# A change to a kernel

A Trainium2 kernel in raw Bass. Each change is traced through the code before it is run; then its result is given, and at the end why.

## The inputs

From the reference program:

~~~python
kernel_name = 'mk_xattn_ffn_d1_seqx_r8_e2d1ea'
~~~

The reference program's inputs, by name, type and shape:

~~~text
x: float32 [4, 256, 128]
ctx_768: float32 [4, 1601, 96]
L0_xattn_Wq: float32 [128, 512]
L0_xattn_Wk: float32 [96, 512]
L0_xattn_Wv: float32 [96, 512]
L0_xattn_Wo: float32 [512, 128]
L0_xattn_bo: float32 [128]
L0_ffn_router_w: float32 [128, 8]
L0_ffn_router_b: float32 [8]
L0_ffn_sw1: float32 [128, 256]
L0_ffn_sb1: float32 [256]
L0_ffn_sw2: float32 [256, 128]
L0_ffn_sb2: float32 [128]
L0_ffn_rw1: float32 [8, 128, 256]
L0_ffn_rb1: float32 [8, 256]
L0_ffn_rw2: float32 [8, 256, 128]
L0_ffn_rb2: float32 [8, 128]
~~~

## The kernel

This version passes the check below. Parts that the changes do not touch are left out, as marked.

~~~python
from contextlib import ExitStack
import concourse.bass as bass
from concourse import mybir
P = 128
WARM = 21
REST_1 = 3
TOP = 2
LAG = 3
SLOTS = 7
ALU = mybir.AluOpType
ACT = mybir.ActivationFunctionType
F32 = mybir.dt.float32
F32R = mybir.dt.float32r
AX = mybir.AxisListType
LN_EPS = 1e-5
def key_units(chunks):
    return [list(range(c, min(c + 2, chunks))) for c in range(0, chunks, 2)]
def plan(batches, pairs, chunks, heads_per_pair, tiles, blocks, halves, experts):
    n_units = len(key_units(chunks))
    order = [(b, p) for b in range(batches) for p in range(pairs)]
    n_order = len(order)
    maxima = [[("ring", ("max", b, p, i, t, k)) for k in range(blocks) for t in range(tiles)
               for i in range(heads_per_pair)] for b, p in order]
    couples = [maxima[0][i:i + heads_per_pair] for i in range(0, len(maxima[0]), heads_per_pair)]
    def keys(n):
        if n >= n_order:
            return []
        b, p = order[n]
        return [("ring", ("k", b, p, 0)), ("ring", ("q", b, p))] + [("ring", ("k", b, p, k)) for k in range(1, blocks)]
    first, second = keys(0), keys(1)
    v0 = [("v0", c) for c in range(chunks)]
    pieces = [sum(couples[i:i + 2], []) for i in range(0, len(couples), 2)]
    out = first[:2] + [("wv", 0)] + first[2:3] + [("ctx0", 3)] + pieces[0] + first[3:4] + v0[:2] + pieces[1]
    out += first[4:] + v0[2:4] + [("m", 0)] + pieces[2] + v0[4:6] + pieces[3]
    out += [("shift", order[0])] + [("stats", t) for t in range(1, batches)]
    rest = v0[6:]
    out += rest[:2]
    for i, x in enumerate(second):
        out += [x] + rest[2 + i:3 + i]
    out += rest[2 + len(second):]
    for n, (b, p) in enumerate(order):
        ahead = maxima[n + 1] if n + 1 < n_order else []
        out += ahead[:3]
        for u in range(n_units):
            out.append(("scores", (b, p, u)))
            out += ahead[2 * u + 3:2 * u + 5]
            if n == n_order - 1 and u == 1:
                out.append(("spread", order[n - 1]))
            if u == 2 and p == 2 and b:
                out.append(("norm", b - 1))
        if ahead:
            out.append(("shift", order[n + 1]))
        vs = [("ring", ("v", b, c)) for c in range(chunks)] if p == 0 and b else []
        projections = keys(n + 2)
        if 0 < n < n_order - 1:
            out.append(("spread", order[n - 1]))
        if vs:
            for i, x in enumerate(projections or vs[:1]):
                out += ([x] if projections else []) + vs[2 * i:2 * i + 2]
            out += vs[2 * len(projections or vs[:1]):]
        else:
            out += projections
        if n == 0:
            out += [("normal", t) for t in range(1, batches)]
        if n == 1:
            out += [("ring", ("xn", 0)), ("ring", ("xn", 1))]
        if b and p == 1:
            out += [("ring", ("y", b - 1)), ("roots", b - 1)]
        if p == 1 and b + 1 < batches:
            out += [("ctx", (b + 1, k)) for k in range(blocks)]
        half, full = b * halves // batches - 1, b and b % (batches // halves) == 0
        if b:
            out += [("ring", ("xt", b - 1))] * (p == 2)
            if full and p == 3:
                out += [("ring", ("router", half)), ("exp", half)]
            if b - 1 and (b - 1) % (batches // halves) == 0:
                out += [("rank", half)] * (p == 0) + [("ring", ("wrow", half))] * (p == 2)
        if n == n_order - 2:
            out += [("w2", e) for e in range(experts)]
        out += [("w1", k) for k, at in enumerate((0, 2, 3)) if n == at]
        out.append(("add", (b, p)))
        out += [("values", (b, p, u, j)) for u, unit in enumerate(key_units(chunks)) for j in range(len(unit))]
        out.append(("sums", (b, p)))
        if n == n_order - 2:
            out += [("w2_low", e) for e in range(experts)]
    return out
def expert_order(half, experts):
    return [experts] + list(range(experts)) if half == 0 else list(range(experts)) + [experts]
def plan_experts(experts, chunks, halves, last_pair):
    b = last_pair[0]
    last = halves - 1
    per = (experts + 1) * chunks
    parts = [(None,)] * last + [(0, 1)]
    amid = {0: [("spread", last_pair)], 1: [("ring", ("y", b))],
            6: [("ring", ("router", last)), ("exp", last)]}
    behind = {2: [("roots", b)], 3: [("norm", b)], 6: [("rank", last)], 7: [("ring", ("wrow", last))]}
    out, n, waiting, weighted = [], 0, [], []
    for h in range(halves):
        for turn, e in enumerate(expert_order(h, experts)):
            new = list(range(n, n + chunks))
            out += [("first", i) for i in new]
            if (h, turn) == (0, 5):
                out.append(("ring", ("xt", b)))
            out += [("weigh", i) for i in new if e < experts]
            if h == 0:
                out += amid.get(turn, [])
            out += [("split", i) for i in weighted]
            weighted = new
            waiting.append(new)
            if len(waiting) > LAG:
                out += [("second", (i, part)) for i in waiting.pop(0) for part in parts[i // per]]
            if h and turn == LAG - 1:
                out.append(("out", (h - 1, None)))
            if h and turn == LAG:
                out.append(("ring", ("back", h - 1, None)))
# ... lines 116 to 126 left out
def build(nc, x, ctxT, Wq, Wk, Wv, Wo, bo, router_w, router_b, sw1, sb1, sw2, sb2, rw1, rb1, rw2, rb2, out):
    B, S, D = x.shape
    C, L = ctxT.shape[1:]
    INNER = Wv.shape[1]
    E, _, H = rw1.shape
    DH = 64
    HEADS = INNER // DH
    PAIRS = HEADS // 2
    T = S // P
    NT = B * T
    FULL = L // P
    REST = L - FULL * P
    CH = FULL + 1
    UNITS = key_units(CH)
    NU = len(UNITS)
    BLOCKS = 4
    BW = -(-L // BLOCKS)
    BW += BW % 2
    SCALE = float(DH) ** -0.5
    NE = E + 1
    HK = H // P
    HALF = 512
    NHALF = B * S // HALF
    TH = HALF // P
    SPREAD_GROUPS = [[range(0, 4), range(4, E)]] + [[range(0, 1), range(1, 4), range(4, E)]] * (NHALF - 1)
    W1_PARTS = (slice(0, PAIRS - 1), slice(PAIRS - 1, PAIRS + 1), slice(PAIRS + 1, NE))
    WLO, W3, W4 = 32, 64, 96
    assert D == P and 2 * DH == P and 0 < REST <= W4
    steps = plan(B, PAIRS, CH, 2, T, BLOCKS, NHALF, NE) + plan_experts(E, HK, NHALF, (B - 1, PAIRS - 1))
    ring_list = [w for kind, w in steps if kind == "ring"]
    ring_no = {w: k for k, w in enumerate(ring_list)}
    sorts = [[w for w in ring_list if w[0] == name] for name in ("v", "back")]
    sorts.append([w for w in ring_list if w[0] not in ("v", "back")])
    nth = {w: k for some in sorts for k, w in enumerate(some)}
    O_BANK = 7
    kinds = [kind for kind, _ in steps]
    ring_banks, ring_last, held, early_last = [], [], {}, {}
    for n, (kind, w) in enumerate(steps):
        if kind == "ring":
            k = len(ring_banks)
            lowest = 2 if n < kinds.index("scores") else 4 if n < kinds.index("first") else 5
            if n > kinds.index("scores") and not early_last:
                early_last.update(held)
            if w[0] == "k" and n > kinds.index("scores"):
                last = (w[1] * PAIRS + w[2] - 1) * NU - 1
                ring_banks.append(2 * ((last - (w[3] < 2)) % 2) + w[3] % 2)
                ring_last.append(None)
                continue
            bank = min(range(lowest, O_BANK), key=lambda i: held.get(i, -1))
            ring_banks.append(bank)
            ring_last.append(held.get(bank))
            held[bank] = k
    LAST_OF_4 = max(k for k, bank in enumerate(ring_banks) if bank == 4)
    hi_no = {w: i for i, w in enumerate(w for w in ring_list if w[0] in ("k", "q"))}
    def quarter(i):
        return slice(i * BW, min((i + 1) * BW, L))
    def unit_no(b, p, u):
        return (b * PAIRS + p) * NU + u
    with ExitStack() as ctx:
        def sb(name, shape, dt=F32):
            return ctx.enter_context(nc.sbuf_tensor(name, shape, dt))
        def sem(name):
            return ctx.enter_context(nc.semaphore(name))
        ident = sb("ident", [P, P])
        x_sb = sb("x_sb", [P, NT, D])
        x1 = x_sb
        xn = sb("xn", [P, NT, D])
        stats = sb("stats", [P, NT, 6])
# ... lines 195 to 207 left out
        KQ = 2 * L + 4 * S
# ... lines 209 to 213 left out
        wv_hi = sb("wv_hi", [C, INNER], F32R)
        wv_lo = sb("wv_lo", [C, INNER], F32R)
        w_all = sb("w_all", [P, 2, 2, INNER], F32R)
        (wq_hi, wq_lo), (wk_hi, wk_lo) = ((w_all[0:rows, 0, i], w_all[0:rows, 1, i]) for i, rows in ((0, D), (1, C)))
        ones_r = sb("ones_r", [P, P], F32R)
        shift_rows = sb("shift_rows", [P, 2, S], F32R)
        wo_sb = sb("wo_sb", [P, PAIRS, D])
        maxes = sb("maxes", [P, 2, 2 * T, BLOCKS])
        neg_row = sb("neg_row", [P, 2, 2 * T], F32R)
        probs = sb("probs", [P, SLOTS, 2, 2 * S])
        wv_sb = probs[0:C, SLOTS - 1, 0, :]
        work = sb("work", [P, 2, 2 * PAIRS * S])
        psum_keys = work[:, 0, :].rearrange("p (a b c) -> p a b c", a=2, b=2)
        ones = sb("ones", [P, DH])
        rden = sb("rden", [P, 2, T])
        inverse = sb("inverse", [P, S])
        repeated = sb("repeated", [P, T, 2, DH])
        oT = work[:, 1, :].rearrange("p (a b c) -> p a b c", a=2, b=PAIRS)
        bo_sb = sb("bo_sb", [P, D])
        bias_rows = sb("bias_rows", [NE * HK, P])
        biasT = sb("biasT", [P, NE * HK])
        turned = sb("turned", [P, 1])
        w1_sb = work[:].rearrange("p a b -> p (a b)")[:, 4 * PAIRS * S - NE * H:].rearrange("p (e h) -> p e h", e=NE)
        w1_hi = sb("w1_hi", [D, NE, H], F32R)
        w1_lo = sb("w1_lo", [D, NE, H], F32R)
        w2_hi = sb("w2_hi", [P, NE, HK, D], F32R)
        w2_sb = raw[:].rearrange("p (e k d) -> p e k d", e=NE, k=HK)
        rw_sb = sb("rw_sb", [D, E])
        rw_hi = sb("rw_hi", [D, E], F32R)
        rw_lo = sb("rw_lo", [D, E], F32R)
        rb_sb = sb("rb_sb", [P, E])
# ... lines 245 to 260 left out
        HID = (B * PAIRS * NU - NU) % SLOTS
        hid = probs[:, HID:HID + 2].rearrange("p a b c -> p (a b) c")
        HIDW = (HID + 2) % SLOTS
        hid_w = probs[:, HIDW:HIDW + 4].rearrange("p a b c -> p (a b) c")
        SPLITS = KQ // HALF
        hid_hi, hid_lo = (t[:, 0:SPLITS * HALF].rearrange("p (n c) -> p n c", c=HALF) for t in (kq_hi, kq_lo))
        def w2_lo(e):
            per = L // (HK * D)
            t = (ctxT_hi_all, ctxT_lo_all)[e // per]
            return t[:, B % 2, e % per * HK * D:(e % per + 1) * HK * D].rearrange("p (k d) -> p k d", k=HK)
        ps = ctx.enter_context(nc.psum_tensor("ps", [P, 8, 512], F32))
        def score_banks(n):
            return ps[:, 2 * (n % 2):2 * (n % 2) + 2, :]
        def ring(k):
            return ps[:, ring_banks[k], :]
        lexp_bank, chosen_bank = (ps[:, O_BANK, i * TH * E:(i + 1) * TH * E].rearrange("p (t e) -> p t e", e=E)
                                  for i in range(2))
        def routing(w):
            return (lexp_bank, chosen_bank) if w == NHALF - 1 else (lexp[:], chosen[:])
        o_bank = ps[:, O_BANK, 0:S]
        sums_bank = ps[:, O_BANK, S:2 * S]
        HID_BANKS = (0, 1, 2, 4)
        HB = len(HID_BANKS)
        def hid_bank(n):
            return ps[:, HID_BANKS[n % HB], :]
        def spread_weights(h, e):
            if h == 0 and e < 4:
                return raw[:, e * HALF:(e + 1) * HALF]
            return v_sb[:, 4 + e if h else e - 4, :]
        def spread_group(h, e):
            return [group for group in SPREAD_GROUPS[h] if e in group][0]
        def out_bank(h, part):
            return ps[:, 3, :] if part is None else ps[:, (O_BANK, 3)[part], 0:S]
        def tokens(h, part):
            return slice(h * HALF, (h + 1) * HALF) if part is None else slice(h * HALF + part * S, h * HALF + part * S + S)
        ctx_hi_ready, ctx_lo_ready = sem("ctx_hi_ready"), sem("ctx_lo_ready")
        wv_hi_ready, w2_hi_ready = sem("wv_hi_ready"), sem("w2_hi_ready")
        kq_hi_ready, rden_ready = sem("kq_hi_ready"), sem("rden_ready")
        wrow_zero = sem("wrow_zero")
        v_taken = sem("v_taken")
        s_ctx0, s_wqk1 = [sem(f"loaded_ctx0_{i}") for i in range(BLOCKS)], sem("loaded_wqk1")
        s_wqk, s_x0, s_x, s_wv = sem("loaded_wqk"), sem("loaded_x0"), sem("loaded_x"), sem("loaded_wv")
        s_ctx = [sem(f"loaded_ctx{b}") for b in range(B)]
        s_wo, s_bias, s_w1, s_w2 = sem("loaded_wo"), sem("loaded_bias"), sem("loaded_w1"), sem("loaded_w2")
        s_shift = [sem(f"shifted_{pair}") for pair in range(B * PAIRS)]
        s_rw, s_b2, s_bo = sem("loaded_router"), sem("loaded_b2"), sem("loaded_bo")
        bo_added, b2_split = sem("bo_added"), sem("b2_split")
        pool_done = sem("pool_done")
        consts_ready = sem("consts_ready")
        w_split, w1_split = sem("w_split"), sem("w1_split")
        rstd_ready = sem("rstd_ready")
        var_ready = sem("var_ready")
        dve_done = sem("dve_done")
        setup_filled = sem("setup_filled")
        setup_taken = sem("setup_taken")
        xn0_ready, xn_ready = sem("xn0_ready"), sem("xn_ready")
        s_bias_turned = sem("bias_turned")
        ring_filled = sem("ring_filled")
        ring_taken = sem("ring_taken")
        sums_filled, sums_taken = sem("sums_filled"), sem("sums_taken")
        spread_filled, inverse_ready = sem("spread_filled"), sem("inverse_ready")
        repeated_ready = sem("repeated_ready")
        max_ready = sem("max_ready")
        scores_ready = sem("scores_ready")
        probs_ready = sem("probs_ready")
        values_done = sem("values_done")
        summed = sem("summed")
        v0_filled, v0_taken = sem("v0_filled"), sem("v0_taken")
        first_ready = sem("first_ready")
        w0_hi_ready, w0_ready, wq0_ready = sem("w0_hi_ready"), sem("w0_ready"), sem("wq0_ready")
        w_rest_hi_ready, w_rest_ready = sem("w_rest_hi_ready"), sem("w_rest_ready")
        logit_ready, lexp_ready, w_ready = sem("logit_ready"), sem("lexp_ready"), sem("w_ready")
        h_ready, hid_ready, hidw_ready = sem("h_ready"), sem("hid_ready"), sem("hidw_ready")
        hid_hi_ready, hid_lo_ready = sem("hid_hi_ready"), sem("hid_lo_ready")
        w2_split = sem("w2_split")
        w_rows_ready, s_rows = sem("w_rows_ready"), [sem(f"kept_rows_{h}") for h in range(NHALF)]
        rows_dram = nc.dram_tensor("weight_rows", (NHALF, E, HALF), F32, kind="Internal").ap()
# ... lines 338 to 341 left out
        def sums_done(b, p):
            return sums_taken, b * PAIRS + p + 1
        def taken(w):
            if w[0] == "v":
                return v_taken, nth[w] + 1
            if w[0] == "back":
                return out_ready, nth[w] + 1
            return ring_taken, nth[w] + 1
        def twice(rows):
            return rows.rearrange("p t (a r) -> p t a r", r=W3)
        def activations(n):
            return hid[:, n % 4, :] if items[n][1] == E else hid_w[:, n % 8, :]
        def key_parts(w):
            pair, k = w[1] * PAIRS + w[2], ring_no[w]
            if w[0] == "q":
                return q_hi[:, pair % 4, :], q_lo[:, pair % 4, :], ring(k)[:, 0:S]
            cs = quarter(w[3])
            first = cs.start - min(cs.start, L - BW)
            return k_hi[:, pair % 2, cs], k_lo[:, pair % 2, cs], ring(k)[:, first:first + cs.stop - cs.start]
        block = ctx.enter_context(nc.Block())
        items = [(h, e, k) for h in range(NHALF) for e in expert_order(h, E) for k in range(HK)]
        NI = len(items)
        LAST_LO = NI - 2 * HK
# ... lines 365 to 368 left out
        LAST_UNIT = B * PAIRS * NU
        LAST_PAIR = (B - 1, PAIRS - 1)
        HID_UNITS = LAST_UNIT - NU + 2
        HID_SUMS = (B * PAIRS - 1) * (NU - 1) + HID_UNITS - (LAST_UNIT - NU) - 1
        assert HID + 2 <= SLOTS and HIDW + 4 <= SLOTS and (HID_UNITS - 1) % SLOTS == HID + 1
        def adds(pair, u):
            return "dve" if u >= NU - 2 or pair == B * PAIRS - 1 else "pool"
# ... lines 376 to 395 left out
        def _(sp):
            xv = x_sb[:].rearrange("p (b j) d -> p b (j d)", j=T)
            xd = x.rearrange("b (p j) d -> p b (j d)", j=T)
            def spread_rows(h, i):
                group = SPREAD_GROUPS[h][i]
                for e in group:
                    sp.dma_start(spread_weights(h, e), rows_dram[h][e:e + 1, :].to_broadcast([P, HALF])
                                 ).then_inc(s_spread[h, group], 16)
            def keep_rows(h):
                sp.wait_ge(w_rows_ready, h + 1)
                sp.dma_start(rows_dram[h], w_rows).then_inc(s_rows[h], 16)
                sp.wait_ge(s_rows[h], 16)
            def load_ctx(b):
                if b:
                    sp.wait_ge(ctx_lo_ready, BLOCKS * b)
                for i in range(1 if b else BLOCKS):
                    cs = slice(0, L) if b else quarter(i)
                    sp.dma_start(ctx_raw[:, cs], ctxT[b][:, cs]).then_inc(s_ctx[b] if b else s_ctx0[i], 16)
            sp.dma_start(xv[:, 0:1], xd[:, 0:1]).then_inc(s_x0, 16)
            sp.dma_start(wk_sb[:, 0:P], Wk[:, 0:P]).then_inc(s_wqk, 16)
# ... lines 416 to 437 left out
            for kind, w in steps:
# ... lines 439 to 454 left out
                if kind == "scores" and w == (B - 2, 2, 0):
                    sp.wait_ge(ctx_lo_ready, BLOCKS * B)
                    sp.dma_start(w2_sb[:, 0:E], rw2.rearrange("e (k p) d -> p e k d", p=P)).then_inc(s_w2, 16)
                    sp.dma_start(w2_sb[:, E], sw2.rearrange("(k p) d -> p k d", p=P)).then_inc(s_w2, 16)
# ... lines 459 to 479 left out
        def _(pool):
            g = nc.gpsimd
            done = [0]
            def own(ins):
                done[0] += 1
                ins.then_inc(pool_done, 1)
            def then_own(ins):
                own(ins)
                pool.wait_ge(pool_done, done[0])
            def inverse_roots(tiles, round_no):
                pool.wait_ge(var_ready, round_no)
                if round_no == 1:
                    g.tensor_tensor(rstd[:, tiles], veps[:, tiles], neg_half[:, tiles], ALU.pow).then_inc(rstd_ready, 1)
                    return
                then_own(g.tensor_scalar(veps[:, tiles], mv[:, tiles, 1], LN_EPS, None, ALU.add))
                then_own(g.tensor_tensor(rstd[:, tiles], veps[:, tiles], neg_half[:, tiles], ALU.pow))
                then_own(g.tensor_tensor(shift[:, tiles], mv[:, tiles, 0], rstd[:, tiles], ALU.mult))
                g.tensor_scalar(shift[:, tiles], shift[:, tiles], -1.0, None, ALU.mult).then_inc(rstd_ready, 1)
            own(g.memset(ones[:], 1.0))
            own(g.memset(neg_half[:], -0.5))
# ... lines 500 to 506 left out
            def low_part(b, i):
                pool.wait_ge(ctx_hi_ready, BLOCKS * b + i + 1)
                cs = quarter(i)
                g.tensor_tensor(ctxT_lo[:, b % 2, cs], ctx_raw[:, cs], ctxT_hi[0:C, b % 2, cs].bitcast(F32),
                                ALU.subtract).then_inc(ctx_lo_ready, 1)
# ... lines 512 to 536 left out
            def added(b, p):
                pool.wait_ge(summed, (b * PAIRS + p + 1) * (NU - 1))
# ... lines 539 to 585 left out
        def _(act):
            def high_part(b, i):
                act.wait_ge(s_ctx[b] if b else s_ctx0[i], 16)
                if b >= 2:
                    act.wait_ge(scores_ready, unit_no(b - 1, 0, 0))
                cs = quarter(i)
                nc.scalar.copy(ctxT_hi[0:C, b % 2, cs], ctx_raw[:, cs]).then_inc(ctx_hi_ready, 1)
            def normal(src, tiles, round_no):
                act.wait_ge(rstd_ready, round_no)
                for t in tiles:
                    ins = nc.scalar.activation(xn[:, t, :], src[:, t, :], ACT.Identity, bias=shift[:, t:t + 1],
                                               scale=rstd[:, t:t + 1])
                ins.then_inc(xn_ready, 1)
            act.wait_ge(s_wqk, 32)
            nc.scalar.copy(wk_hi[:, 0:P], wk_sb[:, 0:P]).then_inc(w0_hi_ready, 1)
            nc.scalar.copy(wq_hi[:, 0:P], wq_sb[:, 0:P]).then_inc(w0_hi_ready, 1)
            for i in range(2):
                high_part(0, i)
            act.wait_ge(setup_filled, 1)
            nc.scalar.copy(xnT_hi[:, 0:S], ps[:, 7, 0:S]).then_inc(first_ready, 1)
            high_part(0, 2)
            for kind, w in steps:
                if kind == "m":
                    act.wait_ge(s_wqk1, 32)
                    nc.scalar.copy(wk_hi[:, P:INNER], wk_sb[:, P:INNER])
                    nc.scalar.copy(wq_hi[:, P:INNER], wq_sb[:, P:INNER]).then_inc(w_rest_hi_ready, 1)
                elif kind == "ctx0":
                    high_part(0, w)
                elif kind == "wv":
                    act.wait_ge(s_wv, 16)
                    nc.scalar.copy(wv_hi[:], wv_sb).then_inc(wv_hi_ready, 1)
                elif kind == "ring" and w[0] in ("k", "q"):
                    act.wait_ge(ring_filled, ring_no[w] + 1)
                    hi, _, src = key_parts(w)
                    nc.scalar.copy(hi, src).then_inc(kq_hi_ready, 1)
                elif kind == "ctx":
                    high_part(*w)
                elif kind == "sums":
                    pair = w[0] * PAIRS + w[1]
                    act.wait_ge(rden_ready, pair + 1)
                    if pair:
                        act.wait_ge(spread_filled, pair)
                    nc.scalar.copy(repeated[:], rden[:].rearrange("p h t -> p t h").unsqueeze(3)
                                   .to_broadcast([P, T, 2, DH])).then_inc(repeated_ready, 1)
                elif kind == "spread":
                    pair = w[0] * PAIRS + w[1]
                    act.wait_ge(spread_filled, pair + 1)
                    if pair:
                        act.wait_ge(sums_taken, pair)
                    nc.scalar.copy(inverse[:], sums_bank).then_inc(inverse_ready, 1)
                elif kind == "normal":
                    normal(x_sb, range(w * T, w * T + T), 2)
                elif kind == "norm":
                    if w == 0:
                        act.wait_ge(*taken(("xn", 1)))
                    normal(x1, range(w * T, (w + 1) * T), w + 3)
                elif kind == "ring" and w[0] == "v":
                    b, c = w[1:]
                    rows = P if c < FULL else REST
                    act.wait_ge(ring_filled, ring_no[w] + 1)
                    act.wait_ge(values_done, unit_no(b - 1, PAIRS - 1, c // 2) + 1)
                    nc.scalar.copy(v_sb[0:rows, c, :], ring(ring_no[w])[0:rows, :]).then_inc(v_taken, 1)
                elif kind == "w2":
                    if w == 0:
                        act.wait_ge(s_w2, 32)
                        act.wait_ge(scores_ready, unit_no(B - 1, 0, 0))
                    nc.scalar.copy(w2_hi[:, w], w2_sb[:, w]).then_inc(w2_hi_ready, 1)
                elif kind == "v0":
                    rows = P if w < FULL else REST
                    act.wait_ge(v0_filled, w + 1)
                    nc.scalar.copy(v_sb[0:rows, w, :], ps[0:rows, w % 2, :]).then_inc(v0_taken, 1)
                elif kind == "scores":
                    n, u = unit_no(*w), w[2]
                    act.wait_ge(scores_ready, n + 1)
                    if n == SLOTS - 1:
                        act.wait_ge(w_split, 1)
                    if n >= SLOTS:
                        act.wait_ge(values_done, n - SLOTS + 1)
                        pair, uu = (n - SLOTS) // NU, (n - SLOTS) % NU
                        act.wait_ge(summed, pair * (NU - 1) + max(uu, 1))
                    src, dst = score_banks(n), probs[:, n % SLOTS]
                    if u == NU - 1:
# ... lines 668 to 675 left out
                elif kind == "split":
# ... lines 677 to 681 left out
                    if items[n][1] == E:
                        act.wait_ge(hid_ready, n + 1)
                    else:
                        act.wait_ge(hidw_ready, weighed[n])
                    nc.scalar.copy(hid_hi[:, n % SPLITS, :], activations(n)).then_inc(hid_hi_ready, 1)
                elif kind == "first":
                    n, e, k = w, items[w][1], items[w][2]
# ... lines 689 to 693 left out
                    c = e * HK + k
                    nc.scalar.activation(hid[:, n % 4, :] if e == E else hid_bank(n), hid_bank(n), ACT.Gelu,
                                         bias=biasT[:, c:c + 1]).then_inc(hid_ready, 1)
        @block.vector
        def _(dve):
            v = nc.vector
            count = [0]
            def then_own(ins):
                count[0] += 1
                ins.then_inc(dve_done, 1)
                dve.wait_ge(dve_done, count[0])
            def halves(hi, lo, src, signal):
                then_own(v.tensor_copy(hi, src))
                v.tensor_tensor(lo, src, hi.bitcast(F32), ALU.subtract).then_inc(signal, 1)
            def moments(src, tiles):
                for t in tiles:
                    ins = v.bn_stats(stats[:, t, :], src[:, t, :])
                then_own(ins)
                for t in tiles:
                    ins = v.bn_aggr(mv[:, t, :], stats[:, t, :])
                return ins
            def quotient(b, p):
                pair = b * PAIRS + p
                dve.wait_ge(inverse_ready, pair + 1)
                if (b, p) in ((0, 0), (0, 2), (1, 0)):
                    dve.wait_ge(w1_split, ((0, 0), (0, 2), (1, 0)).index((b, p)) + 1)
                v.tensor_tensor(oT[:, b % 2, p, :], o_bank, inverse[:], ALU.mult).then_inc(sums_taken, 1)
            def mark_best(w):
                dve.wait_ge(logit_ready, w + 1)
                for t in range(TH):
                    ins = v.max(top8[:, t, :], logit[:, t, 0:E])
                then_own(ins)
                then_own(v.memset(top8[:, :, TOP:8], 1.0))
                for t in range(TH):
                    ins = v.match_replace(low[:, t, 0:E + 8 - TOP], top8[:, t, :], logit[:, t, 0:E + 8 - TOP], 1.0)
                then_own(ins)
                then_own(v.tensor_scalar(mask[:], low[:, :, 0:E], 0.5, None, ALU.is_gt))
            dve.wait_ge(s_x0, 16)
            then_own(moments(x_sb, range(T)))
            v.tensor_scalar(veps[:, 0:T], mv[:, 0:T, 1], LN_EPS, None, ALU.add).then_inc(var_ready, 1)
            dve.wait_ge(rstd_ready, 1)
            for t in range(T):
                ins = v.tensor_scalar(xn[:, t, :], x_sb[:, t, :], mv[:, t, 0:1], rstd[:, t:t + 1],
                                      ALU.subtract, ALU.mult)
            ins.then_inc(xn0_ready, 1)
            dve.wait_ge(w0_hi_ready, 2)
# ... lines 740 to 743 left out
            for kind, w in steps:
                if kind == "scores" and w[:2] == LAST_PAIR and w[2] < NU - 2:
                    add_probabilities(v, dve, then_own, w)
                if kind == "add":
                    add_probabilities(v, dve, then_own, (w[0], w[1], NU - 2))
                    add_probabilities(v, dve, then_own, (w[0], w[1], NU - 1))
                if kind == "sums":
                    dve.wait_ge(sums_filled, w[0] * PAIRS + w[1] + 1)
                    v.reciprocal(rden[:].rearrange("p h t -> p (h t)"), sums_bank[:, 0:2 * T]).then_inc(rden_ready, 1)
                if kind == "spread":
                    quotient(*w)
                if kind == "ring" and w[0] != "v":
# ... lines 756 to 770 left out
                    elif w[0] == "max":
                        _, b, p, i, t, blk = w
                        v.tensor_reduce(maxes[:, p % 2, i * T + t, blk:blk + 1], src[:, 0:BW], AX.X,
                                        ALU.max).then_inc(ring_taken, 1)
                        if (i, t, blk) == (1, T - 1, BLOCKS - 1):
                            dve.wait_ge(*taken(w))
                            pair = b * PAIRS + p
                            if pair >= 2:
# ... lines 779 to 781 left out
                    elif w[0] == "y":
                        dve.wait_ge(bo_added, 1)
                        tiles = range(b * T, (b + 1) * T)
                        v.tensor_tensor(x1[:, b * T:(b + 1) * T, :], src[:, 0:T * D].rearrange("p (t d) -> p t d", t=T),
                                        x_sb[:, b * T:(b + 1) * T, :], ALU.add).then_inc(ring_taken, 1)
                        dve.wait_ge(*taken(w))
                        moments(x1, tiles).then_inc(var_ready, 1)
                    elif w[0] == "xt":
                        halves(xnT_hi[:, b * S:(b + 1) * S], xnT_lo[:, b * S:(b + 1) * S], src[:, 0:S], ring_taken)
                    elif w[0] == "router":
# ... lines 792 to 797 left out
                        v.tensor_tensor(lg, src[:, 0:TH * E].rearrange("p (t e) -> p t e", e=E),
                                        rb_sb[:].unsqueeze(1).to_broadcast([P, TH, E]), ALU.add).then_inc(ring_taken, 1)
                        dve.wait_ge(*taken(w))
                        then_own(v.tensor_reduce(neg_lmax[:], lg, AX.X, ALU.max, negate=True))
                        v.tensor_tensor(lg, lg, neg_lmax[:].unsqueeze(2).to_broadcast([P, TH, E]), ALU.add
# ... lines 803 to 836 left out
                elif kind == "weigh":
# ... lines 838 to 846 left out
                    v.tensor_tensor(hid_w[:, n % 8, :], hid_bank(n), spread_weights(h, e),
                                    ALU.mult).then_inc(hidw_ready, 1)
                elif kind == "split":
                    n = w
# ... lines 851 to 865 left out
        def _(pe):
            mm, turn = nc.tensor.matmul, nc.tensor.transpose
            idr = ident[:]
            def three(dst, a_hi, a_lo, b_hi, b_lo, start=True, stop=True):
                mm(dst, a_hi, b_hi, start=start, stop=False)
                mm(dst, a_hi, b_lo, start=False, stop=False)
                return mm(dst, a_lo, b_hi, start=False, stop=stop)
            def keep_awake(n):
                for _ in range(n):
                    mm(ps[0:DH, 4, 0:DH], ones[:], ones[:], start=True, stop=True)
# ... lines 876 to 883 left out
            def ring_free(k):
                if ring_last[k] is not None:
                    pe.wait_ge(*taken(ring_list[ring_last[k]]))
            def row_sums(b, p):
                pair = b * PAIRS + p
                pe.wait_ge(summed, (pair + 1) * (NU - 1))
                for j in range(2 * T):
                    i, t = divmod(j, T)
                    for half in (slice(0, DH), slice(DH, P)):
                        tokens_of = slice(t * P + half.start, t * P + half.stop)
                        ins = mm(sums_bank[half, j:j + 1], psum_keys[:, pair % 2, i, tokens_of], ones[:, 0:1],
                                 start=True, stop=True)
                ins.then_inc(sums_filled, 1)
            def spread_inverses(b, p):
                pe.wait_ge(repeated_ready, b * PAIRS + p + 1)
                for t in range(T):
                    ins = mm(sums_bank[:, t * P:(t + 1) * P], repeated[:, t].rearrange("p h c -> p (h c)"), idr,
                             start=True, stop=True)
                ins.then_inc(spread_filled, 1)
            for kind, w in steps:
                if kind == "sums":
                    row_sums(*w)
                if kind == "spread":
                    spread_inverses(*w)
                if kind == "ring":
                    k = ring_no[w]
                    dst = ring(k)
                    b = w[1]
                    ring_free(k)
                    if w[0] == "xn":
                        pe.wait_ge(xn_ready, 2 + b)
                        t0 = T + 4 * b
                        t1 = min(t0 + 4, NT)
                        for t in range(t0, t1):
                            ins = turn(dst[:, (t - t0) * P:(t - t0 + 1) * P], xn[:, t, :], idr)
# ... lines 919 to 922 left out
                    elif w[0] == "q":
                        cols, q = slice(w[2] * P, (w[2] + 1) * P), slice(b * S, (b + 1) * S)
                        if w[2] == 0:
                            pe.wait_ge(*(taken(("xn", 1)) if b else (setup_taken, 1)))
                        if (b, w[2]) == (0, 0):
                            pe.wait_ge(wq0_ready, 1)
                        ins = three(dst[:, 0:S], wq_hi[:, cols], wq_lo[:, cols], xnT_hi[:, q], xnT_lo[:, q])
                    elif w[0] == "k":
                        cols, first = slice(w[2] * P, (w[2] + 1) * P), min(w[3] * BW, L - BW)
                        if (b, w[3]) == (0, 0):
                            pe.wait_ge(*((w_rest_ready, 1) if w[2] else (w0_ready, 1)))
                        pe.wait_ge(ctx_lo_ready, BLOCKS * b + w[3] + 1)
                        pair = b * PAIRS + w[2]
                        if pair >= 2:
                            pe.wait_ge(probs_ready, (pair - 1) * NU - (w[3] < 2))
                        ks = slice(first, first + BW)
                        ins = three(dst[:, 0:BW], wk_hi[:, cols], wk_lo[:, cols], ctxT_hi[:, b % 2, ks],
                                    ctxT_lo[:, b % 2, ks])
                    elif w[0] == "v":
                        c = w[2]
                        rows = P if c < FULL else REST
                        pe.wait_ge(ctx_lo_ready, BLOCKS * (b + 1))
                        ks = slice(c * P, c * P + rows)
                        ins = three(dst[0:rows, :], ctxT_hi[0:C, b % 2, ks], ctxT_lo[:, b % 2, ks], wv_hi[:], wv_lo[:])
                    elif w[0] == "max":
                        _, b, p, i, t, blk = w
                        k0 = min(blk * BW, L - BW)
                        pair, rows = b * PAIRS + p, slice(DH * i, DH * i + DH)
                        pe.wait_ge(kq_hi_ready, max(hi_no["q", b, p], hi_no["k", b, p, blk]) + 1)
                        ins = mm(dst[:, 0:BW], q_hi[rows, pair % 4, t * P:(t + 1) * P],
                                 k_hi[rows, pair % 2, k0:k0 + BW], start=True, stop=True)
                    elif w[0] == "y":
                        pe.wait_ge(*sums_done(b, PAIRS - 1))
                        pe.wait_ge(s_wo, 16)
                        for t in range(T):
                            for c in range(PAIRS):
                                ins = mm(dst[:, t * D:(t + 1) * D], oT[:, b % 2, c, t * P:(t + 1) * P], wo_sb[:, c, :],
                                         start=(c == 0), stop=(c == PAIRS - 1))
                    elif w[0] == "xt":
                        pe.wait_ge(xn_ready, B + b)
                        for t in range(T):
                            ins = turn(dst[:, t * P:(t + 1) * P], xn[:, b * T + t, :], idr)
                    elif w[0] == "router":
                        pe.wait_ge(w_split, 2)
                        pe.wait_ge(*taken(("xt", (b + 1) * B // NHALF - 1)))
                        for t in range(TH):
                            q = slice((b * TH + t) * P, (b * TH + t + 1) * P)
# ... lines 970 to 980 left out
                    ins.then_inc(ring_filled, 1)
                elif kind == "scores":
                    b, p, u = w
                    n, pair = unit_no(*w), b * PAIRS + p
# ... lines 985 to 987 left out
                    if n == 1:
                        for bank in (2, 3):
                            pe.wait_ge(*taken(ring_list[early_last[bank]]))
                    if u == 0:
                        following = (b * PAIRS + p + 1) // PAIRS, (p + 1) % PAIRS
                        pe.wait_ge(*taken(("k",) + ((b, p) if pair in (0, B * PAIRS - 1) else following) + (BLOCKS - 1,)))
                        pe.wait_ge(s_shift[pair], 64)
                    if n >= 2:
                        pe.wait_ge(probs_ready, n - 1)
                    banks = score_banks(n)
                    rows, n_c = (REST, 1) if u == NU - 1 else (P, 2)
                    for h in (1, 0):
                        dims = slice(DH * h, DH * h + DH)
                        mm(banks[0:rows, h, 0:n_c * S].rearrange("p (j s) -> p j s", j=n_c), ones_r[dims, 0:rows],
                           shift_rows[dims, p % 2, :].unsqueeze(1).to_broadcast([DH, n_c, S]), start=True, stop=False)
                    for j, c in enumerate(UNITS[u]):
                        ks = slice(c * P, c * P + rows)
                        hi, lo = k_hi[:, pair % 2, ks], k_lo[:, pair % 2, ks]
                        factors = ((hi, q_hi[:, pair % 4, :]), (hi, q_lo[:, pair % 4, :]), (lo, q_hi[:, pair % 4, :]))
                        for i, (keys, queries) in enumerate(factors):
                            for h in (1, 0):
                                dims = slice(DH * h, DH * h + DH)
                                ins = mm(banks[0:rows, h, j * S:(j + 1) * S], keys[dims], queries[dims],
                                         start=False,
                                         stop=(i == len(factors) - 1 and j == n_c - 1))
                    ins.then_inc(scores_ready, 1)
                elif kind == "values":
                    b, p, u, j = w
                    n, pair, c = unit_no(b, p, u), b * PAIRS + p, UNITS[u][j]
                    if j == 0:
                        pe.wait_ge(probs_ready, n + 1)
                        if u == 0 and pair:
                            pe.wait_ge(*sums_done(*divmod(pair - 1, PAIRS)))
                    rows = P if c < FULL else REST
                    if p == 0 and b:
                        pe.wait_ge(*taken(("v", b, c)))
                    for i in range(2):
                        h = 2 * p + i
                        ins = mm(o_bank[DH * i:DH * (i + 1), :], v_sb[0:rows, c, h * DH:(h + 1) * DH],
                                 probs[0:rows, n % SLOTS, i, j * S:(j + 1) * S], start=(c == 0), stop=(c == CH - 1))
                    if c == UNITS[u][-1]:
                        ins.then_inc(values_done, 1)
                elif kind == "v0":
                    c = w
                    rows = P if c < FULL else REST
                    pe.wait_ge(ctx_lo_ready, (c * P + rows - 1) // BW + 1)
                    if c == 0:
                        pe.wait_ge(w_split, 1)
                    if c >= 2:
# ... lines 1037 to 1040 left out
                elif kind == "first":
                    n, (h, e, k) = w, items[w]
                    if n == 0:
                        pe.wait_ge(probs_ready, B * PAIRS * NU)
                        pe.wait_ge(w1_split, 2)
                    if n == HID_BANKS.index(4):
                        pe.wait_ge(*taken(ring_list[LAST_OF_4]))
                    if n >= HB:
                        if items[n - HB][1] == E:
                            pe.wait_ge(hid_ready, n - HB + 1)
                        else:
                            pe.wait_ge(hidw_ready, weighed[n - HB])
                    pe.wait_ge(*taken(("xt", (h + 1) * B // NHALF - 1)))
                    q = slice(h * HALF, (h + 1) * HALF)
                    ks = slice(k * P, (k + 1) * P)
                    three(hid_bank(n), w1_hi[:, e, ks], w1_lo[:, e, ks], xnT_hi[:, q], xnT_lo[:, q]
                          ).then_inc(h_ready, 1)
                elif kind == "second":
# ... lines 1059 to 1062 left out
                    if n % per == 0:
# ... lines 1064 to 1066 left out
                        if h:
                            pe.wait_ge(outT_taken, h)
                        pe.wait_ge(*taken(("wrow", h)))
                        mm(acc, b2_parts[:], wT[:, q], start=True, stop=False)
                    pe.wait_ge(hid_lo_ready, n + 1)
# ... lines 1072 to 1078 left out
_INS = ["x", "ctx_T", "L0_xattn_Wq", "L0_xattn_Wk", "L0_xattn_Wv", "L0_xattn_Wo", "L0_xattn_bo",
        "L0_ffn_router_w", "L0_ffn_router_b", "L0_ffn_sw1", "L0_ffn_sb1", "L0_ffn_sw2", "L0_ffn_sb2",
        "L0_ffn_rw1", "L0_ffn_rb1", "L0_ffn_rw2", "L0_ffn_rb2"]
def kernel(**inputs):
# ... lines 1083 to 1090 left out
    for name in _INS:
        a = _np.ascontiguousarray(given[name])
        arrays[f"in_{name}_dram"] = a
        args.append(nc.dram_tensor(f"in_{name}_dram", a.shape, _mybir.dt.from_np(a.dtype), kind="ExternalInput").ap())
    shape = inputs["x"].shape
    out = nc.dram_tensor("out_0_dram", shape, _mybir.dt.from_np(_np.dtype("float32")), kind="ExternalOutput").ap()
# ... lines 1097 to 1100 left out
~~~

## The check

Each version is built for the chip and then run in the instruction-level simulator with its race detector on. The run must end, and the outputs must be finite and agree with the reference within bounds. A version can fail by a data race, a semaphore race, a deadlock, NaN or inf, wrong values, a read of memory that it has not written, or a refusal by the build. The simulator fills memory that was never written with NaN and refuses most reads of bytes that still belong to an earlier tile.

## Change 1, to the kernel above

~~~diff
--- before.py
+++ after.py
@@ -43,7 +43,7 @@
         out += ahead[:3]
         for u in range(n_units):
             out.append(("scores", (b, p, u)))
-            out += ahead[2 * u + 3:2 * u + 5]
+            out += ahead[2 * u + 4:2 * u + 6] if u else ahead[3:6]
             if n == n_order - 1 and u == 1:
                 out.append(("spread", order[n - 1]))
             if u == 2 and p == 2 and b:
@@ -52,8 +52,9 @@
             out.append(("shift", order[n + 1]))
         vs = [("ring", ("v", b, c)) for c in range(chunks)] if p == 0 and b else []
         projections = keys(n + 2)
-        if 0 < n < n_order - 1:
-            out.append(("spread", order[n - 1]))
+        spread = [("spread", order[n - 1])] if 0 < n < n_order - 1 else []
+        if projections:
+            projections = projections[:2] + spread + projections[2:]
         if vs:
             for i, x in enumerate(projections or vs[:1]):
                 out += ([x] if projections else []) + vs[2 * i:2 * i + 2]
@@ -75,6 +76,8 @@
                 out += [("ring", ("router", half)), ("exp", half)]
             if b - 1 and (b - 1) % (batches // halves) == 0:
                 out += [("rank", half)] * (p == 0) + [("ring", ("wrow", half))] * (p == 2)
+        if not projections:
+            out += spread
         if n == n_order - 2:
             out += [("w2", e) for e in range(experts)]
         out += [("w1", k) for k, at in enumerate((0, 2, 3)) if n == at]
@@ -172,10 +175,12 @@
                 ring_banks.append(2 * ((last - (w[3] < 2)) % 2) + w[3] % 2)
                 ring_last.append(None)
                 continue
-            bank = min(range(lowest, O_BANK), key=lambda i: held.get(i, -1))
+            with_o = w[0] == "max" and n > kinds.index("scores") and w[3:5] == (1, T - 1)
+            bank = O_BANK if with_o else min(range(lowest, O_BANK), key=lambda i: held.get(i, -1))
             ring_banks.append(bank)
             ring_last.append(held.get(bank))
             held[bank] = k
+    with_o = [k for k, bank in enumerate(ring_banks) if bank == O_BANK]
     LAST_OF_4 = max(k for k, bank in enumerate(ring_banks) if bank == 4)
     hi_no = {w: i for i, w in enumerate(w for w in ring_list if w[0] in ("k", "q"))}
     def quarter(i):
@@ -226,7 +231,7 @@
         psum_keys = work[:, 0, :].rearrange("p (a b c) -> p a b c", a=2, b=2)
         ones = sb("ones", [P, DH])
         rden = sb("rden", [P, 2, T])
-        inverse = sb("inverse", [P, S])
+        unscaled = sb("unscaled", [P, S])
         repeated = sb("repeated", [P, T, 2, DH])
         oT = work[:, 1, :].rearrange("p (a b c) -> p a b c", a=2, b=PAIRS)
         bo_sb = sb("bo_sb", [P, D])
@@ -318,7 +323,7 @@
         ring_filled = sem("ring_filled")
         ring_taken = sem("ring_taken")
         sums_filled, sums_taken = sem("sums_filled"), sem("sums_taken")
-        spread_filled, inverse_ready = sem("spread_filled"), sem("inverse_ready")
+        spread_filled, o_copied = sem("spread_filled"), sem("o_copied")
         repeated_ready = sem("repeated_ready")
         max_ready = sem("max_ready")
         scores_ready = sem("scores_ready")
@@ -624,15 +629,10 @@
                     pair = w[0] * PAIRS + w[1]
                     act.wait_ge(rden_ready, pair + 1)
                     if pair:
-                        act.wait_ge(spread_filled, pair)
+                        act.wait_ge(sums_taken, pair)
+                    nc.scalar.copy(unscaled[:], o_bank).then_inc(o_copied, 1)
                     nc.scalar.copy(repeated[:], rden[:].rearrange("p h t -> p t h").unsqueeze(3)
                                    .to_broadcast([P, T, 2, DH])).then_inc(repeated_ready, 1)
-                elif kind == "spread":
-                    pair = w[0] * PAIRS + w[1]
-                    act.wait_ge(spread_filled, pair + 1)
-                    if pair:
-                        act.wait_ge(sums_taken, pair)
-                    nc.scalar.copy(inverse[:], sums_bank).then_inc(inverse_ready, 1)
                 elif kind == "normal":
                     normal(x_sb, range(w * T, w * T + T), 2)
                 elif kind == "norm":
@@ -714,10 +714,10 @@
                 return ins
             def quotient(b, p):
                 pair = b * PAIRS + p
-                dve.wait_ge(inverse_ready, pair + 1)
+                dve.wait_ge(spread_filled, pair + 1)
                 if (b, p) in ((0, 0), (0, 2), (1, 0)):
                     dve.wait_ge(w1_split, ((0, 0), (0, 2), (1, 0)).index((b, p)) + 1)
-                v.tensor_tensor(oT[:, b % 2, p, :], o_bank, inverse[:], ALU.mult).then_inc(sums_taken, 1)
+                v.tensor_tensor(oT[:, b % 2, p, :], sums_bank, unscaled[:], ALU.mult).then_inc(sums_taken, 1)
             def mark_best(w):
                 dve.wait_ge(logit_ready, w + 1)
                 for t in range(TH):
@@ -896,6 +896,8 @@
                 ins.then_inc(sums_filled, 1)
             def spread_inverses(b, p):
                 pe.wait_ge(repeated_ready, b * PAIRS + p + 1)
+                behind = [ring_list[k] for k in with_o if ring_list[k][1] * PAIRS + ring_list[k][2] <= b * PAIRS + p + 2]
+                pe.wait_ge(*taken(behind[-1]))
                 for t in range(T):
                     ins = mm(sums_bank[:, t * P:(t + 1) * P], repeated[:, t].rearrange("p h c -> p (h c)"), idr,
                              start=True, stop=True)
@@ -948,6 +950,8 @@
                         _, b, p, i, t, blk = w
                         k0 = min(blk * BW, L - BW)
                         pair, rows = b * PAIRS + p, slice(DH * i, DH * i + DH)
+                        if k in with_o and pair >= 2:
+                            pe.wait_ge(o_copied, pair - 1)
                         pe.wait_ge(kq_hi_ready, max(hi_no["q", b, p], hi_no["k", b, p, blk]) + 1)
                         ins = mm(dst[:, 0:BW], q_hi[rows, pair % 4, t * P:(t + 1) * P],
                                  k_hi[rows, pair % 2, k0:k0 + BW], start=True, stop=True)
~~~

### Trace

1. The hunks in order.
- `plan`: the maxima of the next pair move from slices `2u+3:2u+5` to `3:6` at u=0, then `2u+4:2u+6`.
- `plan`: `spread` of pair n-1 goes after the first two projections, or after the router and rank steps where there are none.
- Bank choice: maxima with `w[3:5] == (1, T - 1)` after the first scores step use bank 7 (`O_BANK`); `with_o` lists the ring numbers in that bank.
- `inverse` becomes `unscaled` [P, S]; semaphore `inverse_ready` becomes `o_copied`.
- ACT: the "spread" branch goes, with its waits on `spread_filled` and `sums_taken` and its copy. "sums" waits `sums_taken` and copies `o_bank` to `unscaled`.
- DVE: `quotient` waits `spread_filled` and multiplies `sums_bank` by `unscaled`.
- PE: `spread_inverses` waits for the last `with_o` maximum; a `with_o` maximum of pair >= 2 waits `o_copied >= pair - 1`.

2. Sizes. HALF=512 and TH=4. `sums_bank` fills columns S:2S of a 512-column bank, and `hid_bank` style slices agree with S=256, T=2. The list `maxima` has 2·2·4=16 entries per pair. The old slices reach entry 15 only at u=6, so a passing plan that issues all of them needs NU of at least 7. `(HID_UNITS - 1) % SLOTS == HID + 1` fits NU=7. The final unit has one chunk, so CH=13, L exceeds 1536, and BW is at least 386. A maximum in bank 7 therefore covers all of `o_bank` (0:256) and part of `sums_bank`.

3. Are all maxima still issued? New trips: 0..2 first, u=0 gives 3,4,5; u=1 gives 6,7; u=2 gives 8,9; u=3 gives 10,11; u=4 gives 12,13; u=5 gives 14,15; u=6 gives none. All sixteen appear once. Entry index is 4k+2t+i, so bank 7 receives entries 3, 7, 11 and 15. The first three entries of pair 1 are not among them.

4. Could a middle-pair maximum destroy the unnormalised result? Take n=5. Maxima of pair 6 go to bank 7 after `pe.wait_ge(o_copied, 5)`. Count 5 is the copy for pair 4, the pair whose values were issued last. That copy follows `act.wait_ge(rden_ready, pair + 1)`, so DVE has read the sums, and those were filled by PE after the values. PE matmuls complete in program order, per the Trainium skill's TensorE page. The maximum is ordered behind both readers.

5. Then spread(4): `behind` selects pairs up to 4+2=6, and its last entry is entry 15 of pair 6. `pe.wait_ge(*taken(behind[-1]))` orders the spread after the DVE reduction. `quotient` waits `spread_filled >= 5`. Values of pair 5 wait `sums_done` of pair 4, which follows the quotient. Neither `sums_bank` nor `o_bank` is overwritten early here.

6. Is `unscaled` overwritten while DVE reads it? For pair n, ACT waits `sums_taken >= n`, the quotient of pair n-1. That wait also covers `repeated`, since the quotient itself waited for `spread_filled >= n`. The reuse closes without the deleted ACT waits.

7. Does the new order form a cycle? At a bank-7 maximum of pair n+1, PE needs copy n-1. ACT reaches it at the "sums" step of n-1, earlier in the plan. It needs DVE's reciprocal from that step and quotient n-2, which sits earlier still. Spread n-1 needs maxima already issued. Pair 15 at u=1 issues spread(14), where the last `with_o` entry is of pair 15, also already issued. The final spread has the same entry available. With B=4 as an example the chain goes backwards in the plan; other B gives the same relation. `w1_split` for (0,0), (0,2) and (1,0) is asked for at n=1, 3, 5, while w1 steps stand at n=0, 2, 3. Their exact handlers are left out.

8. Operands. `sums_bank` is the only PSUM tensor input of the multiply, and `unscaled` is SBUF of the same size as `inverse`. ACT may read PSUM. The VectorE output goes to SBUF. These are legal, and the space does not grow.

9. What about the first trip, n=0? Pair 1's entries 3, 7, 11, 15 go to bank 7. The guard `if k in with_o and pair >= 2` skips `o_copied`, reasonable because no values exist yet. The old setup data in bank 7 is behind `setup_taken`, waited for by the first q. Entries 7, 11 and 15 wait for their bank predecessor through `ring_free`. Entry 15 is issued after scores u=5.

10. Who orders entry 15's DVE reader before the first values of pair 0? Those write `o_bank` with `start=(c == 0)`, in bank 7 columns 0:256. Their waits are:
`pe.wait_ge(probs_ready, n + 1)` and `if u == 0 and pair: pe.wait_ge(*sums_done(...))`.
Pair 0 skips the second, and no spread precedes it at n=0, so the new wait in `spread_inverses` does not occur either.

11. Could an intervening PE instruction imply that order? After entry 15 come scores u=6 and the keys of pair 2: k0, q, k1, k2, k3. Non-bank-7 rings other than these k rings rotate through 4, 5, 6. Entries 12, 13 and 14 occupy them, so q takes the oldest, entry 12's bank, and `ring_free` waits only until entry 12 is reduced. Late k rings have `ring_last` None and wait `ctx_lo_ready` and `probs_ready`, at most (2-1)·7=7. "shift", "w1" and "add" show no PE wait here.

12. Does `probs_ready` imply DVE progress? ACT's scores for n=0..6 wait `scores_ready` and, at n=6, `w_split >= 1`. That split was already awaited by PE for `v0`. The `values_done` and `summed` waits begin at n=7. ACT's key and q copies wait `ring_filled` only. None of these implies that DVE has performed `tensor_reduce(... src[:, 0:BW] ...)` for entry 15. Three lines inside the PE scores branch are left out, as are ACT lines 668-675; the printed waits give no order.

13. Does another later wait come in time? `row_sums(0,0)` waits `summed >= 6`, which includes DVE additions behind entry 15, but it comes after all values of pair 0. `taken(("k", ...))` is asked for at the scores of pair 1, also too late. The PE write and the DVE read therefore overlap in bytes and bank with no path between them. The Trainium skill's PSUM page also states that two engines on one bank and quadrant at the same time is a collision error, with no arbitration.

14. Weighing. Steady state is well closed: `o_copied`, `taken(behind[-1])` and `sums_done` form a complete chain. Pair 0 lacks the last link, since both guards depend on a preceding pair. Timing might put the reduction long before the write, so values may stay right, but an ordering-based race detector would report it. No deadlock or stale name was found in the printed lines. The forecast is a data race in bank 7 between pair 1's last maximum reduction and pair 0's first values matmul.

Verdict before the run: it fails with a data race (chance of passing: 23 in 100).

### Result

The version failed with a data race.

~~~text
PsumBankConflict: PSUM bank conflict (core 0): PE WRITE(ps) and the earlier DVE READ(ps) both use PSUM bank 7, partitions 0-31, and nothing orders them: the earlier instruction is DVE instruction #64 and engine PE is only synchronized with DVE instructions through #61.
Prior Instruction I-1859 : DVE TensorReduce wait:S[ring_filled]>=42 out=[dt.float32@maxes_set+31:[[32, 128], [1, 1]]] in=[dt.float32@ps_set+3584:[[4096, 128], [1, 402]]] op=AluOpType.max axis=AxisListType.X  update:S[ring_taken]++1
Current Instruction I-3415 :  PE Matmult wait:S[probs_ready]>=1 out=[dt.float32@ps_set+3584:[[4096, 64], [1, 256]]] in=[dt.float32@probs_set:[[7168, 128], [1, 256]], dt.float32@v_sb_set:[[6656, 128], [1, 64]]] start_tensor_calc=True stop_tensor_calc=False tile_size=(128, 64) tile_position=(0, 0) 
~~~

## Trying a fix

Steps 10 to 13 found this fault. The read is pair 1's last maximum: `maxes_set+31` is `p % 2` = 1, column 3, block 3. The write is pair 0's first values matmul. DVE #61 against #64 matches step 11's wait for entry 12 only. Pair 0 needs its own `taken` wait.

~~~diff
--- before.py
+++ after.py
@@ -1023,4 +1023,6 @@
                         if u == 0 and pair:
                             pe.wait_ge(*sums_done(*divmod(pair - 1, PAIRS)))
+                        if u == 0 and not pair:
+                            pe.wait_ge(*taken(("max", 0, 1, 1, T - 1, BLOCKS - 1)))
                     rows = P if c < FULL else REST
                     if p == 0 and b:
~~~

The new wait puts the reductions of all four bank-7 maxima of pair 1 before pair 0's values. Later pairs keep `sums_done`, whose quotient follows a spread that already waited for the maxima ahead. The reduction precedes these values in the plan and needs nothing from them, so no cycle is expected. The remaining risk is a second fault in left-out lines that relied on the deleted ACT waits; it weighs less than the closed chain. Chance of passing: 85 in 100.

The patched version passed the check.

The run confirms that the added wait supplies the missing order; the patched version was not run on a chip. The patch cures the fault. It gives up only the overlap of pair 0's first values matmul with pair 1's outstanding maximum reductions, and keeps the whole change. The pass also shows that the risk named in the forecast, left-out lines that relied on the deleted ACT waits, did not show up in this check.

## Why change 1 failed

The deciding rule is in the Trainium skill's PSUM page: accesses of two engines to one bank and quadrant must be ordered. The page says the chip does not arbitrate: an overlap raises an error and spoils the read.

In the passing kernel `range(lowest, O_BANK)` kept every maximum out of bank 7, so pair 0's values needed no wait on a maximum's reduction. On the chip the fault would show only if the matmul starts writing before the reduction has finished reading; that was not run.

The trace in hindsight. The forecast was right. Steps 10, 11 and 13 decided it, and they hold. The sizes in the trace, S=256 and thirteen chunks, agree with the message: the write has 256 columns and the `v_sb_set` row is 6656, which is 13·512. Steps 11 to 13 rested partly on left-out PE and ACT lines; the result settles that none of them orders this pair. Step 7's pair 15 used an assumed B=4, and its `w1` handlers are left out; the run of the patched version shows no deadlock there.

To carry over. When a PSUM bank gains a second use guarded by waits that start with a later pair, trace the first pair separately: find which wait orders its first write behind the new reader.
